# A change to a kernel

A Trainium2 kernel in Tile for eight cores. Each change is traced through the code before it is run; then its result is given, and at the end why.

## The reference

~~~python
import numpy as np
import jax
import jax.numpy as jnp
def _softmax(x, axis=-1):
    return jax.nn.softmax(x, axis=axis)
def _gelu(x):
    return jax.nn.gelu(x, approximate=True)
def _silu(x):
    return jax.nn.silu(x)
def _sigmoid(x):
    return jax.nn.sigmoid(x)
def _layernorm(x, axis=-1, eps=1e-05):
    m = jnp.mean(x, axis=axis, keepdims=True)
    v = jnp.var(x, axis=axis, keepdims=True)
    return (x - m) / jnp.sqrt(v + eps)
def _scatter_add(tgt, idx, src, axis=0):
    return tgt.at[idx].add(src)
def _segment_sum(src, seg, n):
    return jax.ops.segment_sum(src, seg, n)
kernel_name = 'mk_seq_postln_d1_jaxref_r4_7d7797'
def setup_float32(seed: int=0):
    np.random.seed(seed)
    _w = jnp.asarray
    def _L0_attn_setup():
        import jax, jax.numpy as jnp
        import numpy as np
        EMBED_DIM = 256
        NUM_HEADS = 16
        BLOCK_SIZE = 128
        GLOBAL_EVERY = 24
        def make_block_sparse_mask(seq_len):
            bi = jnp.arange(seq_len) // BLOCK_SIZE
            is_global = bi % GLOBAL_EVERY == 0
            allowed = (bi[:, None] == bi[None, :]) | is_global[:, None] | is_global[None, :]
            return jnp.where(allowed, 0.0, -jnp.inf).astype(jnp.float32)
        key = jax.random.key(0)
        k_x, k_w, k_wo = jax.random.split(key, 3)
        B, L, D = (1, 1024, EMBED_DIM)
        x = jax.random.normal(k_x, (B, L, D), dtype=jnp.float32)
        w_qkv = jax.random.normal(k_w, (3 * D, D), dtype=jnp.float32) * 0.02
        b_qkv = jnp.zeros((3 * D,), dtype=jnp.float32)
        w_out = jax.random.normal(k_wo, (D, D), dtype=jnp.float32) * 0.02
        b_out = jnp.zeros((D,), dtype=jnp.float32)
        return {'x': x, 'w_qkv': w_qkv, 'b_qkv': b_qkv, 'w_out': w_out, 'b_out': b_out}
    _L0_attn_in = _L0_attn_setup()
    def _L0_ffn_setup():
        import jax, jax.numpy as jnp
        import numpy as np
        B, S, D = (4, 128, 256)
        E, K, H = (64, 8, 64)
        ES, HS = (2, 512)
        key = jax.random.key(0)
        ks = jax.random.split(key, 8)
        scale = 0.02
        rn = lambda k, shape, s: jax.random.normal(k, shape, jnp.float32) * s
        return {'x': rn(ks[0], (B, S, D), 1.0), 'router_w': rn(ks[1], (D, E), scale), 'router_b': jnp.zeros((E,), jnp.float32), 'w1': rn(ks[2], (E, D, H), scale), 'b1': jnp.zeros((E, H), jnp.float32), 'w2': rn(ks[3], (E, H, D), scale), 'b2': jnp.zeros((E, D), jnp.float32), 'sw1': rn(ks[4], (ES, D, HS), scale), 'sb1': jnp.zeros((ES, HS), jnp.float32), 'sw2': rn(ks[5], (ES, HS, D), scale), 'sb2': jnp.zeros((ES, D), jnp.float32)}
    _L0_ffn_in = _L0_ffn_setup()
    _d = {'L0_attn_x': _L0_attn_in['x'], 'L0_attn_w_qkv': _L0_attn_in['w_qkv'], 'L0_attn_b_qkv': _L0_attn_in['b_qkv'], 'L0_attn_w_out': _L0_attn_in['w_out'], 'L0_attn_b_out': _L0_attn_in['b_out'], 'L0_ffn_router_w': _L0_ffn_in['router_w'], 'L0_ffn_router_b': _L0_ffn_in['router_b'], 'L0_ffn_w1': _L0_ffn_in['w1'], 'L0_ffn_b1': _L0_ffn_in['b1'], 'L0_ffn_w2': _L0_ffn_in['w2'], 'L0_ffn_b2': _L0_ffn_in['b2'], 'L0_ffn_sw1': _L0_ffn_in['sw1'], 'L0_ffn_sb1': _L0_ffn_in['sb1'], 'L0_ffn_sw2': _L0_ffn_in['sw2'], 'L0_ffn_sb2': _L0_ffn_in['sb2']}
    _x0 = _d['L0_attn_x']
    _d['L0_attn_x'] = jax.random.normal(jax.random.fold_in(jax.random.key(0), 1), (4, 1024, 256), dtype=_x0.dtype)
    del _x0
    return _d
def reference_float32(L0_attn_x, L0_attn_w_qkv, L0_attn_b_qkv, L0_attn_w_out, L0_attn_b_out, L0_ffn_router_w, L0_ffn_router_b, L0_ffn_w1, L0_ffn_b1, L0_ffn_w2, L0_ffn_b2, L0_ffn_sw1, L0_ffn_sb1, L0_ffn_sw2, L0_ffn_sb2):
    def _L0_attn_ref(x, w_qkv, b_qkv, w_out, b_out):
        import jax, jax.numpy as jnp
        import numpy as np
        EMBED_DIM = 256
        NUM_HEADS = 16
        BLOCK_SIZE = 128
        GLOBAL_EVERY = 24
        def make_block_sparse_mask(seq_len):
            bi = jnp.arange(seq_len) // BLOCK_SIZE
            is_global = bi % GLOBAL_EVERY == 0
            allowed = (bi[:, None] == bi[None, :]) | is_global[:, None] | is_global[None, :]
            return jnp.where(allowed, 0.0, -jnp.inf).astype(jnp.float32)
        B, L, D = x.shape
        H = NUM_HEADS
        hd = D // H
        mask = make_block_sparse_mask(L)
        qkv = x @ w_qkv.T + b_qkv
        q, k, v = jnp.split(qkv, 3, axis=-1)
        q = q.reshape(B, L, H, hd).transpose(0, 2, 1, 3)
        k = k.reshape(B, L, H, hd).transpose(0, 2, 1, 3)
        v = v.reshape(B, L, H, hd).transpose(0, 2, 1, 3)
        scale = 1.0 / jnp.sqrt(jnp.asarray(hd, dtype=x.dtype))
        scores = jnp.einsum('bhqd,bhkd->bhqk', q * scale, k) + mask
        attn = jax.nn.softmax(scores, axis=-1)
        out = jnp.einsum('bhqk,bhkd->bhqd', attn, v)
        out = out.transpose(0, 2, 1, 3).reshape(B, L, D)
        return out @ w_out.T + b_out
    def _L0_ffn_ref(x, router_w, router_b, w1, b1, w2, b2, sw1, sb1, sw2, sb2):
        import jax, jax.numpy as jnp
        import numpy as np
        B, S, D = (4, 128, 256)
        E, K, H = (64, 8, 64)
        ES, HS = (2, 512)
        b_, s_, d_ = x.shape
        xf = x.reshape(-1, d_)
        probs = jax.nn.softmax(xf @ router_w + router_b, axis=-1)
        tw, ti = jax.lax.top_k(probs, K)
        tw = tw / jnp.sum(tw, axis=-1, keepdims=True)
        def body(acc, p):
            W1, B1, W2, B2, e = p
            h = jax.nn.silu(xf @ W1 + B1) @ W2 + B2
            cw = jnp.sum(jnp.where(ti == e, tw, 0.0), axis=-1)
            return (acc + cw[:, None] * h, None)
        routed, _ = jax.lax.scan(body, jnp.zeros_like(xf), (w1, b1, w2, b2, jnp.arange(w1.shape[0])))
        def shared_mlp(W1, B1, W2, B2):
            return jax.nn.silu(xf @ W1 + B1) @ W2 + B2
        shared = jnp.sum(jax.vmap(shared_mlp)(sw1, sb1, sw2, sb2), axis=0)
        return (routed + shared).reshape(b_, s_, d_)
    x = L0_attn_x
    x = _layernorm(x + _L0_attn_ref(x, L0_attn_w_qkv, L0_attn_b_qkv, L0_attn_w_out, L0_attn_b_out), axis=-1)
    x = _layernorm(x + _L0_ffn_ref(x, L0_ffn_router_w, L0_ffn_router_b, L0_ffn_w1, L0_ffn_b1, L0_ffn_w2, L0_ffn_b2, L0_ffn_sw1, L0_ffn_sb1, L0_ffn_sw2, L0_ffn_sb2), axis=-1)
    return x
_drawn_inputs = setup_float32
def setup_float32(seed=0):
    import zlib
    import numpy as np
    out = dict(_drawn_inputs(seed))
    spreads = {'L0_attn_b_qkv': (0.0, 0.1),
     'L0_attn_b_out': (0.0, 0.1),
     'L0_ffn_router_b': (0.0, 0.401),
     'L0_ffn_b1': (0.0, 0.8),
     'L0_ffn_b2': (0.0, 0.1),
     'L0_ffn_sb1': (0.0, 0.1),
     'L0_ffn_sb2': (0.0, 0.1)}
    factors = {'L0_attn_w_qkv': 8.0, 'L0_ffn_w1': 6.144, 'L0_ffn_w2': 5.796}
    for name, (base, spread) in spreads.items():
        noise = np.random.default_rng([zlib.crc32(name.encode()), seed]).standard_normal(out[name].shape)
        drawn = base * np.exp(spread * noise) if base else spread * noise
        out[name] = jnp.asarray(drawn.astype(out[name].dtype))
    for name, factor in factors.items():
        out[name] = (out[name] * factor).astype(out[name].dtype)
    return out
def setup_inputs():
    return {k: jnp.asarray(v).astype(jnp.bfloat16) for k, v in setup_float32(0).items()}
def reference(**inputs):
    out = reference_float32(**{k: v.astype(jnp.float32) for k, v in inputs.items()})
    return jax.tree.map(lambda v: v.astype(jnp.bfloat16), out)
~~~

## The kernel

This version passes the check below. Parts that the changes do not touch are left out, as marked.

~~~python
import concourse.bass as bass
from concourse import mybir
F32 = mybir.dt.float32
BF16 = mybir.dt.bfloat16
F16 = mybir.dt.float16
AF = mybir.ActivationFunctionType
ALU = mybir.AluOpType
AX = mybir.AxisListType.X
ENG = mybir.EngineType
P = 128
def input_shard_spec():
    return {"L0_attn_x": (("core_a", "core_b"), None, None)}
def kernel(tc, ins, outs):
    nc = tc.nc
    out = outs[0]
    x = ins["L0_attn_x"][:, :, :].rearrange("o s d -> (o s) d")
    with (
        tc.sbuf_pool(name="const", bufs=1) as cp,
        tc.sbuf_pool(name="work", bufs=3) as wp,
        tc.psum_pool(name="psm", bufs=2) as psm,
        tc.psum_pool(name="pse", bufs=3) as pse,
        tc.psum_pool(name="pso", bufs=1) as pso,
        tc.manual_schedule(engines={ENG.SP, ENG.Pool}),
    ):
        ident = cp.tile([P, P], BF16, name="ident")
        warm = cp.tile([P, 512], BF16, name="warm")
# ... lines 27 to 31 left out
        brqk = cp.tile([36, 4, 32], BF16, name="brqk")
        nc.vector.memset(brqk[:], 0.0)
        nc.vector.memset(brqk[0:4, :, 16:17], 1.0)
        wTp = cp.tile([P, 2, 2, 16, 32], BF16, name="wTp")
        nc.vector.memset(wTp[:, :, :, :, 16:32], 0.0)
        hv = nc.vector.partition_id() % 2
        idf = cp.tile([P, P], F16, name="idf")
        ngp = cp.tile([P, 4, 4, 4, 32], F16, name="ngp")
        va = cp.tile([P, 8, 16, 17], F16, name="va")
        pXs = [cp.tile([P, 2, n, 2, P], F16, name=f"pX{i}") for i, n in enumerate((4, 4, 2, 2))]
        mhalf = cp.tile([P, 2], F32, name="mhalf")
        cwT = cp.tile([66, 512], BF16, name="cwT")
        xs = cp.tile([P, 8, 256], BF16, name="xs")
        xres0 = cp.tile([P, 256], BF16, name="xres0")
        xa = x.rearrange("(a r) d -> r a d", a=2)
        wqkv = cp.tile([P, 6, 256], BF16, name="wqkv")
        wo = cp.tile([P, 2, 256], BF16, name="wo")
        brow = cp.tile([40, P], BF16, name="brow")
        bvc = cp.tile([P, 2, 1], BF16, name="bvc")
        bo_row = cp.tile([1, 256], BF16, name="bo_row")
        rw = cp.tile([P, 2, 64], BF16, name="rw")
        rb_bc = cp.tile([P, 64], BF16, name="rb_bc")
        w1s = cp.tile([P, 2, 64, 64], BF16, name="w1s")
        w2s = cp.tile([P, 32, 256], BF16, name="w2s")
        sw1s = cp.tile([P, 2, 2, 512], BF16, name="sw1s")
        sw2s = cp.tile([P, 2, 4, 256], BF16, name="sw2s")
        b2s = cp.tile([66, 256], BF16, name="b2s")
        scr = cp.tile([P, 1], BF16, name="scr")
# ... lines 60 to 98 left out
        wTv = cp.tile([P, 2, 256], BF16, name="wTv")
        woT = cp.tile([P, 2, 256], BF16, name="woT")
        xT = cp.tile([P, 2, 1024], BF16, name="xT")
        xTo = cp.tile([P, 2, P], BF16, name="xTo")
        bcol = cp.tile([P, 40], F32, name="bcol")
        bqk = cp.tile([P, 8], F32, name="bqk")
        pw = pso.tile([P, 512], F32, name="pw", tag="o")
        for i in range(7):
            nc.tensor.matmul(pw[:], lhsT=warm[:, 0:P], rhs=warm[:], start=True, stop=True)
        pt = psm.tile([P, 2, 1024], BF16, name="pt", tag="m")
# ... lines 109 to 111 left out
        def w_copy(cp_, k):
            cp_(
                wTp[:, k, :, :, 0:16].rearrange("p s a d -> p (s a) d"),
                pt[:, k, 0:512].rearrange("p (a d) -> p a d", d=16),
            )
        def x_transposes(c):
            if c == 0:
                pxm = psm.tile([P, 2, 1024], BF16, name="px", tag="m")
                px = [pxm[:, 0, 0:512], pxm[:, 1, 0:512]]
            else:
                px = [pse.tile([P, 1024], BF16, name="pxe", tag="e")[:, 0:512] for _ in range(2)]
            for k in range(2):
                for t in range(4):
                    nc.tensor.transpose(
                        px[k][:, t * P : t * P + P], xs[:, c * 4 + t, k * P : k * P + P], ident[:]
                    )
            nc.scalar.copy(xT[:, 0, c * 512 : c * 512 + 512], px[0])
            nc.vector.tensor_copy(xT[:, 1, c * 512 : c * 512 + 512], px[1])
        w_copy(nc.scalar.copy, 0)
        w_copy(nc.vector.tensor_copy, 1)
        x_transposes(0)
        x_transposes(1)
        nc.scalar.copy(wTv[:, 0, :], pt[:, 0, 512:768])
        nc.scalar.copy(wTv[:, 1, :], pt[:, 1, 512:768])
        nc.vector.tensor_copy(
            xTo[:].rearrange("p k (a s r) -> p k a s r", a=2, s=1),
            xT[:, :, 0:256].rearrange("p k (a s r) -> p k a s r", a=2, s=2)[:, :, :, bass.ds(hv, 1), :],
        )
        pb_ = pso.tile([P, 1024], BF16, name="pb_", tag="o")
        nc.tensor.transpose(pb_[:, 0:36], brqk[:].rearrange("r j c -> r (j c)"), ident[0:36, 0:36])
        nc.vector.tensor_copy(bqk[:, 4:8], pb_[:, 0:4])
        nc.vector.tensor_scalar(bqk[:, 0:4], pb_[:, 32:36], 0.25, None, ALU.mult)
        qa = cp.tile([P, 4, 512], F16, name="qa")
        qb = cp.tile([P, 4, 512], F16, name="qb")
        kT = cp.tile([P, 4, 1024], F16, name="kT")
        kT8 = kT[:].rearrange("p u (t k) -> p u t k", k=P)
        def q_proj(u):
            pq = pse.tile([P, 512], F32, name="pq", tag="e")
            for k in range(2):
                lq = wTp[:, k, 0, 4 * u : 4 * u + 4, :].rearrange("p a d -> p (a d)")
                nc.tensor.matmul(
                    pq[:, 0:P], lhsT=lq, rhs=xTo[:, k, :], start=(k == 0), stop=False, skip_group_check=True
                )
                nc.tensor.matmul(
                    pq[:, P:512], lhsT=lq, rhs=xT[:, k, 256:640], start=False, stop=(k == 1), skip_group_check=True
                )
            nc.scalar.activation(qa[:, u, :], pq[:], AF.Identity, bias=bqk[:, u : u + 1], scale=0.25)
        def k_proj(u, c, eng=None):
            pk = pse.tile([P, 512], F32, name="pk", tag="e")
            for k in range(2):
                nc.tensor.matmul(
                    pk[:],
                    lhsT=wTp[:, k, 1, 4 * u : 4 * u + 4, :].rearrange("p a d -> p (a d)"),
# ... lines 165 to 169 left out
            if eng == "dve":
                nc.vector.tensor_scalar(kT[:, u, c * 512 : c * 512 + 512], pk[:], kb, None, ALU.add)
            else:
                nc.scalar.activation(kT[:, u, c * 512 : c * 512 + 512], pk[:], AF.Identity, bias=kb)
        def v_proj(c):
            pv = pse.tile([P, 2, 256], F32, name="pv", tag="e")
            for i in range(2):
                for k in range(2):
                    nc.tensor.matmul(
                        pv[:, i, :],
                        lhsT=xT[:, k, (2 * c + i) * P : (2 * c + i) * P + P],
# ... lines 181 to 183 left out
                    )
            nc.scalar.copy(
                va[:, 2 * c : 2 * c + 2, :, :].rearrange("p t a d -> p (t a) d")[:, :, 0:16],
                pv[:].rearrange("p t (a d) -> p (t a) d", d=16),
            )
        bvb = cp.tile([P, 2, P], BF16, name="bvb")
        bo2 = cp.tile([P, 256], F32, name="bo2")
        res = cp.tile([P, 4, 256], F32, name="res")
        ones = cp.tile([1, P], BF16, name="ones")
        nc.gpsimd.memset(ones[:], 1.0)
        nc.gpsimd.tensor_copy(bvb[:], bvc[:].to_broadcast([P, 2, P]))
        def side_consts():
            po = pse.tile([P, 1024], BF16, name="po", tag="e")
            for t in range(2):
                for k in range(2):
                    nc.tensor.transpose(
                        po[:, k * 256 + t * P : k * 256 + t * P + P], wo[:, t, k * P : k * P + P], ident[:]
                    )
            nc.scalar.copy(woT[:].rearrange("p k d -> p (k d)"), po[:, 0:512])
        def side_consts3():
            pbc = pse.tile([P, 1024], BF16, name="pbc", tag="e")
            nc.tensor.transpose(pbc[:, 0:40], brow[:], ident[0:40, 0:40])
            nc.vector.tensor_copy(bcol[:], pbc[:, 0:40])
        def side_consts2():
            pbv = pse.tile([P, 512], F32, name="pbv", tag="e")
            for k in range(2):
                nc.tensor.matmul(
                    pbv[:, 0:256], lhsT=bvb[:, k, :], rhs=woT[:, k, :], start=(k == 0), stop=False, skip_group_check=True
                )
            nc.tensor.matmul(pbv[:, 0:256], lhsT=ones[:], rhs=bo_row[:], start=False, stop=True, skip_group_check=True)
            nc.scalar.copy(bo2[:], pbv[:, 0:256])
            nc.gpsimd.tensor_tensor(res[:, 0, :], xres0[:], bo2[:], ALU.add)
            for t in range(1, 4):
                nc.gpsimd.tensor_tensor(res[:, t, :], xs[:, t + 1, :], bo2[:], ALU.add)
        mB = cp.tile([P, 2, 4, 2], F32, name="mB")
        mC = cp.tile([64, 2, 2, 4], F32, name="mC")
        ob = cp.tile([P, 4, 256], F16, name="ob")
        def max_steps(c, g):
            def far(jj, part, end=False):
                ka = 256 + 384 * part
                ps = psm.tile([P, 2, 512], F32, name="psx", tag="m")
                def mm(ui, j2):
                    r = (2 * jj + j2) * 32
                    nc.tensor.matmul(
                        ps[ui * 64 : ui * 64 + 64, j2, 0:384],
                        lhsT=qa[r : r + 32, 2 * g + ui, 0:64],
                        rhs=kT[r : r + 32, 2 * g + ui, ka : ka + 384],
                        start=True,
                        stop=True,
                        tile_position=(r, ui * 64),
                    )
                def fin():
                    nc.vector.tensor_reduce(
                        mB[:, g, 2 * jj : 2 * jj + 2, part], ps[:, :, 0:384], AX, ALU.max, negate=True
                    )
                    if end:
                        far_end()
                return [lambda ui=ui, j2=j2: mm(ui, j2) for ui in range(2) for j2 in range(2)], fin
            def far_end():
                nc.vector.tensor_tensor(mB[:, g, :, 0], mB[:, g, :, 0], mB[:, g, :, 1], ALU.min)
                for ui in range(2):
                    nc.vector.tensor_copy(mC[:, g, ui, :], mB[ui * 64 : ui * 64 + 64, g, :, 0])
            def near_end():
                nc.vector.tensor_tensor(
                    ngp[0:64, 2 * g : 2 * g + 2, 0, :, 16],
                    ngp[0:64, 2 * g : 2 * g + 2, 0, :, 16],
                    mC[:, g, :, :],
                    ALU.min,
                )
            def near(u, jj, end=False):
                ps = psm.tile([P, 2, 2, 256], F32, name="ps1", tag="m")
                def mm(t2, j2):
                    t = 2 * c + t2
                    r = (2 * jj + j2) * 32
                    nc.tensor.matmul(
                        ps[:, j2, t2, :].rearrange("p (a k) -> p a k", a=2),
                        lhsT=qa[r : r + 32, u, t * P : t * P + P],
                        rhs=kT8[r : r + 32, u, 0 : t + 2 : t + 1, :],
                        start=True,
                        stop=True,
                    )
                def fin():
                    nc.vector.tensor_reduce(
                        ngp[:, u, 2 * c : 2 * c + 2, 2 * jj : 2 * jj + 2, 16].rearrange("p t j -> p j t"),
                        ps[:],
                        AX,
                        ALU.max,
                        negate=True,
                    )
                    if end:
                        near_end()
                return [lambda t2=t2, j2=j2: mm(t2, j2) for t2 in range(2) for j2 in range(2)], fin
            u0, u1 = 2 * g, 2 * g + 1
            if c == 0:
                steps = [
                    lambda: near(u0, 0),
                    lambda: near(u0, 1),
                    lambda: near(u1, 0),
                    lambda: far(0, 0),
                    lambda: far(0, 1),
                    lambda: far(1, 0),
                    lambda: far(1, 1, True),
                    lambda: near(u1, 1, True),
                ]
                if g == 1:
                    steps = steps[3:7] + steps[0:3] + steps[7:]
                return steps
            return [lambda u=u, jj=jj: near(u, jj) for u in (u0, u1) for jj in range(2)]
        def weave(*parts, n=2):
            queues = [list(mms) for mms, _ in parts]
            while any(queues):
                for q in queues:
                    for f in q[0:n]:
                        f()
                    del q[0:n]
            for _, fin in parts:
                fin()
        def max_insert(c, g, by_dve=False):
            q = slice(c * 256, c * 256 + 256)
            if by_dve:
                pgt = psm.tile([P, 2, 2, P], F16, name="pgt", tag="m")
                for ui in range(2):
                    for t2 in range(2):
                        nc.tensor.transpose(
                            pgt[:, ui, t2, :], ngp[:, 2 * g + ui, 2 * c + t2, :, :].rearrange("p j c -> p (j c)"), idf[:]
                        )
                nc.vector.tensor_tensor(
                    qb[:, 2 * g : 2 * g + 2, q],
                    pgt[:].rearrange("p u t q -> p u (t q)"),
                    qa[:, 2 * g : 2 * g + 2, q],
                    ALU.add,
                )
                return
            pg = pse.tile([P, 2, 256], F32, name="pg", tag="e")
            for ui in range(2):
                u = 2 * g + ui
                nc.tensor.matmul(
                    pg[:, ui, :],
                    lhsT=idf[:],
                    rhs=qa[:, u, q],
                    start=(ui == 0),
                    stop=False,
                    skip_group_check=True,
                )
                for t2 in range(2):
                    nc.tensor.matmul(
                        pg[:, ui, t2 * P : t2 * P + P],
                        lhsT=ngp[:, u, 2 * c + t2, :, :].rearrange("p j c -> p (j c)"),
                        rhs=idf[:],
                        start=False,
                        stop=True,
                        skip_group_check=True,
                    )
            nc.scalar.copy(qb[:, 2 * g : 2 * g + 2, c * 256 : c * 256 + 256], pg[:])
        last_pT = [None]
        wide = [False]
        def scores(pieces, pX=None):
            w = sum(q1 - q0 for _, _, _, q0, q1 in pieces[0])
            if wide[0]:
                psw = psm.tile([P, 2, 512], F32, name="psw", tag="m")
                ps = [psw[:, j2, :] for j2 in range(2)]
            else:
                ps = [pse.tile([P, 512], F32, name="ps2", tag="e")[:] for _ in range(2)]
            if pX is None:
                pT = wp.tile([P, 2, 512], F16, name="pT", bufs=6)
                dst = [pT[:, j2, 0:w] for j2 in range(2)]
            else:
                pT = pX
                dst = [pX[:, j2, :, :, 0:64].rearrange("p k u q -> p (k u) q") for j2 in range(2)]
# ... lines 353 to 355 left out
            def mm(i, j2, off):
                j, u, kt, q0, q1 = pieces[j2][i]
                nc.tensor.matmul(
                    ps[j2][:, off : off + q1 - q0],
                    lhsT=kT[j * 32 : j * 32 + 32, u, kt * P : kt * P + P],
                    rhs=qb[j * 32 : j * 32 + 32, u, q0:q1],
                    start=True,
                    stop=True,
                )
            mms = []
            off = 0
            for i in range(len(pieces[0])):
                for j2 in range(2):
                    mms.append(lambda i=i, j2=j2, off=off: mm(i, j2, off))
                off += pieces[0][i][4] - pieces[0][i][3]
            def fin():
                if is_wide:
                    if pX is None:
                        nc.scalar.activation(pT[:, :, 0:w], psw[:, :, 0:w], AF.Exp)
                    else:
                        nc.scalar.activation(
                            pX[:].rearrange("p j k u q -> p j (k u) q")[:, :, :, 0:64],
# ... lines 378 to 387 left out
        def attend_steps(c, g):
            st = {}
            own = [(2 * c + t2 + 1, (2 * c + t2) * P) for t2 in range(2)]
            def views():
                if "pos" not in st:
                    pos = pso.tile([P, 512], F32, name="pos", tag="o")
                    st["pos"] = pos
                    st["pov"] = pos[:, 0:272].rearrange("p (t a d) -> p t a d", t=2, a=8)
                return st["pov"]
            def near_s(u, jj):
                st[u, jj], step = scores(
                    [
                        [(j, u, 0, c * 256, c * 256 + 256)] + [(j, u, kt, q0, q0 + P) for kt, q0 in own]
                        for j in (2 * jj, 2 * jj + 1)
                    ]
                )
                return step
            def near_v(u, jj):
                first = "pos" not in st
                pov = views()
                pA = st[u, jj]
                for j2 in range(2):
                    j = 2 * jj + j2
                    for t2 in range(2):
                        for i, kt in enumerate((0, own[t2][0])):
                            nc.tensor.matmul(
# ... lines 414 to 416 left out
                                start=first,
                                stop=False,
                                skip_group_check=True,
                            )
                            first = False
            def far_s(jj, kts):
                st["x", jj, kts], step = scores(
                    [
                        [(j, 2 * g + ui, kt, 0, 64) for kt in kts for ui in range(2)]
                        for j in (2 * jj, 2 * jj + 1)
                    ],
                    pXs[jj if len(kts) == 4 else 2 + jj],
                )
                return step
            def far_v(jj, kts):
                pov = views()
                pX = st["x", jj, kts]
                for j2 in range(2):
                    j = 2 * jj + j2
                    for i, kt in enumerate(kts):
                        for ui in range(2):
                            nc.tensor.matmul(
                                pov[:, 0, ui * 4 + j, :],
                                lhsT=pX[:, j2, i, ui, :],
                                rhs=va[:, kt, 4 * (2 * g + ui) + j, :],
                                start=False,
                                stop=False,
                                skip_group_check=True,
                            )
            def close():
                pov = views()
                rd = wp.tile([P, 2, 8], F32, name="rd")
                obv = ob[:, 2 * c : 2 * c + 2, g * P : g * P + P].rearrange("p t (a d) -> p t a d", d=16)
                nc.vector.reciprocal(rd[:], pov[:, :, :, 16])
                nc.vector.tensor_tensor(
                    obv, pov[:, :, :, 0:16], rd[:].unsqueeze(3).to_broadcast([P, 2, 8, 16]), ALU.mult
                )
            u0, u1 = 2 * g, 2 * g + 1
            order = [(u0, g if c == 0 else 1), (u0, 1 - g if c == 0 else 0), (u1, 1), (u1, 0)]
            if c == 0:
                order += [(1, (2, 3, 4, 5)), (0, (2, 3, 4, 5)), (1, (6, 7)), (0, (6, 7))]
            pairs = []
            for a, b in order:
                if isinstance(b, tuple):
                    pairs.append((lambda a=a, b=b: far_s(a, b), lambda a=a, b=b: far_v(a, b)))
                else:
                    pairs.append((lambda a=a, b=b: near_s(a, b), lambda a=a, b=b: near_v(a, b)))
            return pairs, close
        oT = cp.tile([P, 2, 512], F16, name="oT")
        x1 = cp.tile([P, 4, 256], F16, name="x1")
        x1T = cp.tile([P, 2, 512], F16, name="x1T")
        mine0 = cp.tile([P, 2, 256], BF16, name="mine0")
        every0 = cp.tile([P, 8, 2, 256], BF16, name="every0")
        mine1 = [cp.tile([P, 256], BF16, name=f"mine1{t2}") for t2 in range(2)]
        every1 = [cp.tile([P, 8, 256], BF16, name=f"every1{t2}") for t2 in range(2)]
        cwd = [nc.dram_tensor(f"cwd{c}", [64, 256], BF16) for c in range(2)]
        cwb = [cp.tile([P, 32, 256], BF16, name=f"cwb{c}") for c in range(2)]
        def layernorm(dst, y):
            n = y.shape[1]
            st = wp.tile([P, n, 6], F32, name=f"st{n}")
            mv = wp.tile([P, n, 2], F32, name=f"mv{n}")
            for i in range(n):
                nc.vector.bn_stats(st[:, i, :], y[:, i, :])
            for i in range(n):
                nc.vector.bn_aggr(mv[:, i, :], st[:, i, :])
            rs = wp.tile([P, n], F32, name=f"rs{n}")
            ve = wp.tile([P, n], F32, name=f"ve{n}")
            nc.vector.tensor_scalar(ve[:], mv[:, :, 1], 1e-5, None, ALU.add)
            nc.gpsimd.tensor_tensor(rs[:], ve[:], mhalf[:, 0:n], ALU.pow)
            def finish():
                for i in range(n):
                    nc.vector.tensor_scalar(
                        dst[:, i, :], y[:, i, :], mv[:, i, 0:1], rs[:, i : i + 1], ALU.subtract, ALU.mult
                    )
            return finish
        def post_steps(c):
            ts = (2 * c, 2 * c + 1)
            sl = slice(c * 256, c * 256 + 256)
            st = {}
            pool, tag = pse, "e"
            def p1():
                pto = pool.tile([P, 2, 2, P], F16, name="pto", tag=tag)
                for t in ts:
                    for k in range(2):
                        nc.tensor.transpose(pto[:, k, t % 2, :], ob[:, t, k * P : k * P + P], idf[:])
                nc.vector.tensor_copy(oT[:, :, sl], pto[:].rearrange("p k t q -> p k (t q)"))
            def p2():
                pa = pool.tile([P, 2, 256], F32, name="pa", tag=tag)
                for t in ts:
                    for k in range(2):
                        nc.tensor.matmul(
                            pa[:, t % 2, :],
                            lhsT=oT[:, k, t * P : t * P + P],
                            rhs=woT[:, k, :],
                            start=(t % 2 == 0 and k == 0),
                            stop=(k == 1),
                            skip_group_check=True,
                        )
                y = wp.tile([P, 2, 256], F32, name="y", bufs=1)
                nc.vector.tensor_tensor(y[:], pa[:], res[:, 2 * c : 2 * c + 2, :], ALU.add)
                st["norm"] = layernorm(x1[:, 2 * c : 2 * c + 2, :], y[:])
            def p3():
                ptx = pool.tile([P, 2, 2, P], F16, name="ptx", tag=tag)
                for t in ts:
                    for k in range(2):
                        nc.tensor.transpose(
                            ptx[:, k, t % 2, :], x1[:, t, :].rearrange("p (c k) -> p k c", k=2)[:, k, :], idf[:]
                        )
                nc.vector.tensor_copy(x1T[:, :, sl], ptx[:].rearrange("p k t q -> p k (t q)"))
            def r1():
                pl = pool.tile([P, 2, 64], F32, name="pl", tag=tag)
                for t2 in range(2):
                    t = 2 * c + t2
                    for k in range(2):
                        nc.tensor.matmul(
                            pl[:, t2, :],
                            lhsT=x1T[:, k, t * P : t * P + P],
# ... lines 534 to 537 left out
                lg = wp.tile([P, 2, 64], F32, name="lg", bufs=2)
                nc.vector.tensor_tensor(lg[:], pl[:], rb_bc[:].unsqueeze(1).to_broadcast([P, 2, 64]), ALU.add)
                m8 = wp.tile([P, 2, 8], F32, name="m8")
                for t2 in range(2):
                    nc.vector.max(m8[:, t2, :], lg[:, t2, :])
                dl = wp.tile([P, 2, 64], F32, name="dl", bufs=2)
                nc.vector.tensor_tensor(dl[:], lg[:], m8[:, :, 0:1].to_broadcast([P, 2, 64]), ALU.subtract)
                z = wp.tile([P, 2, 64], F32, name="z", bufs=2)
                for t2 in range(2):
                    nc.vector.match_replace(z[:, t2, :], m8[:, t2, :], lg[:, t2, :], -3.0e38)
                sel = wp.tile([P, 2, 64], F32, name="sel", bufs=2)
                nc.vector.tensor_tensor(sel[:], z[:], lg[:], ALU.not_equal)
                st["dl"], st["sel"] = dl, sel
            def r2():
                sel = st["sel"]
                th = wp.tile([P, 2, 64], F32, name="th", bufs=2)
                nc.scalar.activation(th[:], st["dl"][:], AF.Tanh, scale=0.5)
                de = wp.tile([P, 2, 64], F32, name="de", bufs=2)
                nc.vector.tensor_scalar(de[:], th[:], -1.0, 1.0, ALU.mult, ALU.add)
                nc.vector.reciprocal(de[:], de[:])
                em = wp.tile([P, 2, 64], F32, name="em", bufs=2)
                nc.vector.scalar_tensor_tensor(em[:], th[:], 1.0, sel[:], ALU.add, ALU.mult)
                sm = wp.tile([P, 2], F32, name="sm")
                for t2 in range(2):
# ... lines 562 to 564 left out
                rc = wp.tile([P, 2], F32, name="rc")
                nc.vector.reciprocal(rc[:], sm[:])
                cw = wp.tile([P, 2, 64], BF16, name="cw")
# ... lines 568 to 570 left out
            def r3():
                pc = pse.tile([P, 2, P], BF16, name="pc", tag="e")
                for t2 in range(2):
                    nc.tensor.transpose(pc[0:64, t2, :], st["cw"][:, t2, :], ident[:])
                nc.vector.tensor_copy(
                    cwT[0:64, c * 256 : c * 256 + 256], pc[0:64, :, :].rearrange("p t q -> p (t q)")
# ... lines 577 to 579 left out
                for m0, m1 in ((0, 4), (4, 16), (16, 32)):
                    for e in range(2):
                        nc.sync.dma_start(
                            out=cwb[c][e * 64 : e * 64 + 64, m0:m1, :], in_=cv[e, m0:m1, :].partition_broadcast(64)
                        )
            return [p1, p2, p3, r1, r2, r3, lambda: st["norm"]()]
        def ffn_steps(c):
            sl = slice(c * 256, c * 256 + 256)
            st = {}
            last = c == 1
            def one(grp):
                shared = grp < 2
                ph = psm.tile([P, 4, 256], F32, name="ph", tag="m")
                for i in range(4):
                    mi = 4 * (grp - 2) + i
                    for k in range(2):
                        if shared:
                            lhsT = sw1s[:, grp, k, i * P : i * P + P]
                        else:
                            lhsT = w1s[:, k, 2 * mi : 2 * mi + 2, :].rearrange("p e h -> p (e h)")
                        nc.tensor.matmul(ph[:, i, :], lhsT=lhsT, rhs=x1T[:, k, sl], start=(k == 0), stop=(k == 1))
                hs = wp.tile([P, 4, 256], BF16, name="hs", bufs=10)
                for i in range(4):
# ... lines 603 to 605 left out
            def mul(grp):
                if grp >= 2:
                    hs = st[grp]
                    m0 = 4 * (grp - 2)
                    n = 2 if last and grp == 9 else 4
                    for i in range(0, 4, n):
                        nc.vector.tensor_tensor(
                            hs[:, i : i + n, :], hs[:, i : i + n, :], cwb[c][:, m0 + i : m0 + i + n, :], ALU.mult
                        )
            def two(grp, tiles=(0, 1)):
                if grp == 0:
                    if c == 0:
                        acc = pso.tile([P, 2, 256], F32, name="acc", tag="o")
                        st["acc"] = [acc[:, 0, :], acc[:, 1, :]]
                        st["all"] = acc
                    else:
                        st["acc"] = [pse.tile([P, 256], F32, name=f"acc{t2}", tag="e")[:] for t2 in range(2)]
                acc = st["acc"]
                for t2 in tiles:
                    for i in range(4):
                        w2 = sw2s[:, grp, i, :] if grp < 2 else w2s[:, 4 * (grp - 2) + i, :]
                        nc.tensor.matmul(
                            acc[t2],
                            lhsT=st[grp][:, i, t2 * P : t2 * P + P],
                            rhs=w2,
                            start=(grp == 0 and i == 0 and (t2 == 0 or c == 1)),
                            stop=(grp == 9 and i == 3),
                            skip_group_check=True,
                        )
                    if grp == 2:
                        t = 2 * c + t2
                        nc.tensor.matmul(
                            acc[t2],
                            lhsT=cwT[:, t * P : t * P + P],
                            rhs=b2s[:],
                            start=False,
                            stop=False,
                            skip_group_check=True,
                        )
                    if grp == 1 and c == 1:
                        nc.tensor.matmul(
                            acc[t2], lhsT=idf[:], rhs=x1[:, 2 + t2, :], start=False, stop=False, skip_group_check=True
                        )
            def close(t2=None):
                if c == 0:
                    z2 = wp.tile([P, 2, 256], F32, name="y", bufs=1)
                    nc.vector.tensor_tensor(z2[:], st["all"][:], x1[:, 0:2, :], ALU.add)
                    layernorm(mine0[:], z2[:])()
                else:
                    layernorm(mine1[t2][:].unsqueeze(1), st["acc"][t2].unsqueeze(1))()
            return [lambda i=i: one(i) for i in range(10)], [lambda i=i: mul(i) for i in range(10)], two, close
        of = out[:, :, :].rearrange("b s d -> (b s) d")
        o4 = of.rearrange("(r t p) d -> p r t d", r=8, t=4)
# ... lines 659 to 682 left out
        v_proj(2)
        v_proj(3)
        pA = post_steps(0)
        pB = post_steps(1)
        eat, closes = [], {}
        for c, g in ((0, 0), (0, 1), (1, 0), (1, 1)):
            pairs, close = attend_steps(c, g)
            eat += pairs
            closes[len(eat) - 1] = close
        fill = {
            17: [side_consts3],
            6: [lambda: max_insert(0, 1)],
            11: [lambda: max_insert(1, 0)],
            13: [lambda: max_insert(1, 1, True)],
            19: [pA[0]],
            21: [pA[1]],
        }
        with tc.manual_schedule():
            weave(mx[8]())
            weave(mx[9]())
            side_consts()
            max_insert(0, 0)
            side_consts2()
            weave(mx[10]())
            nc.scalar.activation(scr[:], warm[:, 0:1], AF.Exp)
            done = 0
            def values(n):
                nonlocal done
                while done <= n:
                    eat[done][1]()
                    if done in closes:
                        closes[done]()
                    done += 1
            for i in range(14):
                parts = [eat[i][0]()]
                if i > 0:
                    parts.insert(0, mx[10 + i]())
                weave(*parts, n=16 if i < 2 else 2)
                values({10: 7, 11: 7, 12: 9, 13: 11}.get(i, i - 3))
                for f in fill.get(i, []):
                    f()
            for i in range(14, 24, 2):
# ... lines 725 to 729 left out
                for f in fill.get(i + 1, []):
                    f()
                values(12 if i == 14 else i - 1)
            pT_last = last_pT[0]
            nc.scalar.activation(scr[:], pT_last[:, 0, 0:1], AF.Silu)
            pA[6]()
            pA[2]()
            while done < 24:
                eat[done][1]()
                done += 1
            pw2 = psm.tile([P, 512], F32, name="pw2", tag="m")
            nc.tensor.matmul(pw2[:], lhsT=warm[:, 0:P], rhs=warm[:], start=True, stop=True)
            closes[23]()
        with tc.manual_schedule(), tc.collective(
            replica_groups=[list(range(8))], shared_outs=[every0[:], every1[0][:], every1[1][:]], sems=3
        ) as cc:
            recv = cc.sems
            oneA, mulA, twoA, closeA = ffn_steps(0)
            oneB, mulB, twoB, closeB = ffn_steps(1)
            one = oneA + oneB
            mul = mulA + mulB
            two = [lambda i=i: twoA(i) for i in range(10)] + [lambda i=i: twoB(i) for i in range(6)]
            before = {0: [pA[3], pA[4]], 2: [pB[0]], 3: [pA[5], pB[1]]}
            after = {3: [two[0]], 4: [two[1]], 5: [mul[2], pB[2], mul[3]], 6: [two[2], pB[3]]}
# ... lines 754 to 788 left out
~~~

## The check

Each version is built for the chip and then run in the instruction-level simulator with its race detector on. The run must end, and the outputs must be finite and agree with the reference within bounds. A version can fail by a data race, a semaphore race, a deadlock, NaN or inf, wrong values, a read of memory that it has not written, or a refusal by the build. The simulator fills memory that was never written with NaN and refuses most reads of bytes that still belong to an earlier tile. Tile gives a tile its slot at its first write; tiles of one tag take their slots in the order in which the code first writes them, while other ready work may be reordered; a deadlock over slots is found when the kernel is built.

## Change 1, to the kernel above

~~~diff
--- before.py
+++ after.py
@@ -205,21 +205,27 @@
             nc.tensor.transpose(pbc[:, 0:40], brow[:], ident[0:40, 0:40])
             nc.vector.tensor_copy(bcol[:], pbc[:, 0:40])
         def side_consts2():
-            pbv = pse.tile([P, 512], F32, name="pbv", tag="e")
-            for k in range(2):
-                nc.tensor.matmul(
-                    pbv[:, 0:256], lhsT=bvb[:, k, :], rhs=woT[:, k, :], start=(k == 0), stop=False, skip_group_check=True
-                )
-            nc.tensor.matmul(pbv[:, 0:256], lhsT=ones[:], rhs=bo_row[:], start=False, stop=True, skip_group_check=True)
-            nc.scalar.copy(bo2[:], pbv[:, 0:256])
-            nc.gpsimd.tensor_tensor(res[:, 0, :], xres0[:], bo2[:], ALU.add)
-            for t in range(1, 4):
-                nc.gpsimd.tensor_tensor(res[:, t, :], xs[:, t + 1, :], bo2[:], ALU.add)
+            def part(n):
+                if n == 0:
+                    st["pbv"] = pso.tile([P, 512], F32, name="pbv", tag="o")
+                pbv = st["pbv"]
+                if n < 2:
+                    nc.tensor.matmul(
+                        pbv[:, 0:256], lhsT=bvb[:, n, :], rhs=woT[:, n, :], start=(n == 0), stop=False, skip_group_check=True
+                    )
+                    return
+                nc.tensor.matmul(pbv[:, 0:256], lhsT=ones[:], rhs=bo_row[:], start=False, stop=True, skip_group_check=True)
+                nc.vector.tensor_copy(bo2[:], pbv[:, 0:256])
+                nc.gpsimd.tensor_tensor(res[:, 0, :], xres0[:], bo2[:], ALU.add)
+                for t in range(1, 4):
+                    nc.gpsimd.tensor_tensor(res[:, t, :], xs[:, t + 1, :], bo2[:], ALU.add)
+            st = {}
+            return [lambda n=n: part(n) for n in range(3)]
         mB = cp.tile([P, 2, 4, 2], F32, name="mB")
         mC = cp.tile([64, 2, 2, 4], F32, name="mC")
         ob = cp.tile([P, 4, 256], F16, name="ob")
         def max_steps(c, g):
-            def far(jj, part, end=False):
+            def far(jj, part):
                 ka = 256 + 384 * part
                 ps = psm.tile([P, 2, 512], F32, name="psx", tag="m")
                 def mm(ui, j2):
@@ -236,11 +242,10 @@
                     nc.vector.tensor_reduce(
                         mB[:, g, 2 * jj : 2 * jj + 2, part], ps[:, :, 0:384], AX, ALU.max, negate=True
                     )
-                    if end:
-                        far_end()
                 return [lambda ui=ui, j2=j2: mm(ui, j2) for ui in range(2) for j2 in range(2)], fin
             def far_end():
                 nc.vector.tensor_tensor(mB[:, g, :, 0], mB[:, g, :, 0], mB[:, g, :, 1], ALU.min)
+            def far_end2():
                 for ui in range(2):
                     nc.vector.tensor_copy(mC[:, g, ui, :], mB[ui * 64 : ui * 64 + 64, g, :, 0])
             def near_end():
@@ -250,7 +255,7 @@
                     mC[:, g, :, :],
                     ALU.min,
                 )
-            def near(u, jj, end=False):
+            def near(u, jj, end=()):
                 ps = psm.tile([P, 2, 2, 256], F32, name="ps1", tag="m")
                 def mm(t2, j2):
                     t = 2 * c + t2
@@ -270,23 +275,18 @@
                         ALU.max,
                         negate=True,
                     )
-                    if end:
-                        near_end()
+                    for f in end:
+                        f()
                 return [lambda t2=t2, j2=j2: mm(t2, j2) for t2 in range(2) for j2 in range(2)], fin
             u0, u1 = 2 * g, 2 * g + 1
             if c == 0:
-                steps = [
-                    lambda: near(u0, 0),
-                    lambda: near(u0, 1),
-                    lambda: near(u1, 0),
-                    lambda: far(0, 0),
-                    lambda: far(0, 1),
-                    lambda: far(1, 0),
-                    lambda: far(1, 1, True),
-                    lambda: near(u1, 1, True),
-                ]
-                if g == 1:
-                    steps = steps[3:7] + steps[0:3] + steps[7:]
+                fars = [lambda jj=jj, part=part: far(jj, part) for jj in range(2) for part in range(2)]
+                if g == 0:
+                    steps = [lambda: near(u0, 0), lambda: near(u0, 1)] + fars
+                    steps += [lambda: near(u1, 0, (far_end,)), lambda: near(u1, 1, (far_end2, near_end))]
+                else:
+                    steps = fars + [lambda: near(u0, 0, (far_end,)), lambda: near(u0, 1, (far_end2,))]
+                    steps += [lambda: near(u1, 0), lambda: near(u1, 1, (near_end,))]
                 return steps
             return [lambda u=u, jj=jj: near(u, jj) for u in (u0, u1) for jj in range(2)]
         def weave(*parts, n=2):
@@ -499,22 +499,24 @@
                 for t in ts:
                     for k in range(2):
                         nc.tensor.transpose(pto[:, k, t % 2, :], ob[:, t, k * P : k * P + P], idf[:])
+                p2a()
                 nc.vector.tensor_copy(oT[:, :, sl], pto[:].rearrange("p k t q -> p k (t q)"))
+            def p2a():
+                st["pa"] = pool.tile([P, 2, 256], F32, name="pa", tag=tag)
+                nc.vector.tensor_copy(st["pa"][:], res[:, 2 * c : 2 * c + 2, :])
             def p2():
-                pa = pool.tile([P, 2, 256], F32, name="pa", tag=tag)
+                pa = st["pa"]
                 for t in ts:
                     for k in range(2):
                         nc.tensor.matmul(
                             pa[:, t % 2, :],
                             lhsT=oT[:, k, t * P : t * P + P],
                             rhs=woT[:, k, :],
-                            start=(t % 2 == 0 and k == 0),
+                            start=False,
                             stop=(k == 1),
                             skip_group_check=True,
                         )
-                y = wp.tile([P, 2, 256], F32, name="y", bufs=1)
-                nc.vector.tensor_tensor(y[:], pa[:], res[:, 2 * c : 2 * c + 2, :], ALU.add)
-                st["norm"] = layernorm(x1[:, 2 * c : 2 * c + 2, :], y[:])
+                st["norm"] = layernorm(x1[:, 2 * c : 2 * c + 2, :], pa[:])
             def p3():
                 ptx = pool.tile([P, 2, 2, P], F16, name="ptx", tag=tag)
                 for t in ts:
@@ -689,20 +691,23 @@
             pairs, close = attend_steps(c, g)
             eat += pairs
             closes[len(eat) - 1] = close
+        bias = side_consts2()
         fill = {
+            0: [bias[0]],
+            1: [bias[1]],
+            2: [bias[2]],
             17: [side_consts3],
             6: [lambda: max_insert(0, 1)],
             11: [lambda: max_insert(1, 0)],
-            13: [lambda: max_insert(1, 1, True)],
+            15: [lambda: max_insert(1, 1, True)],
             19: [pA[0]],
             21: [pA[1]],
         }
         with tc.manual_schedule():
             weave(mx[8]())
             weave(mx[9]())
+            max_insert(0, 0)
             side_consts()
-            max_insert(0, 0)
-            side_consts2()
             weave(mx[10]())
             nc.scalar.activation(scr[:], warm[:, 0:1], AF.Exp)
             done = 0
@@ -737,8 +742,6 @@
             while done < 24:
                 eat[done][1]()
                 done += 1
-            pw2 = psm.tile([P, 512], F32, name="pw2", tag="m")
-            nc.tensor.matmul(pw2[:], lhsT=warm[:, 0:P], rhs=warm[:], start=True, stop=True)
             closes[23]()
         with tc.manual_schedule(), tc.collective(
             replica_groups=[list(range(8))], shared_outs=[every0[:], every1[0][:], every1[1][:]], sems=3
~~~

### Trace

1. The diff, in order.
 - `side_consts2`: becomes three parts; `pbv` moves from `pse` tag "e" to `pso` tag "o" (bufs=1); the `bo2` copy moves from ScalarE to VectorE.
 - `far`, `far_end`, `far_end2`, `near`: the reductions of `mB` and the copies into `mC` move from the last far step into `near` steps.
 - `steps`: a new order for g=0, the same order for g=1, still 8 steps each.
 - `p1`/`p2a`/`p2`: VectorE writes `res` into the new PSUM tile `pa` (tag "e"), and the four matmuls then run with `start=False`; `y` is gone and layernorm reads `pa`.
 - `fill`: `bias[0..2]` go to trips 0, 1 and 2; `max_insert(1, 1, True)` goes from 13 to 15.
 - `max_insert(0, 0)` now precedes `side_consts()`; `pw2` and its matmul are removed.

2. `pbv` on tag "o". Could the single slot be held against `pos`, giving a deadlock? The earlier tiles of "o" are `pw` and `pb_`, and `pb_` is read into `bqk` earlier. `bias[0]` runs in the fill of trip 0 and writes `pbv` first. `bias[2]` runs in the fill of trip 2, with its read `nc.vector.tensor_copy(bo2[:], pbv[:, 0:256])`. The first `views()` comes from `values(i - 3)`: trip 0 gives -3, trip 2 gives -1, trip 3 gives 0. So `pos` is first written at trip 3, after the last reader of `pbv` in code order, and there is no cycle.

3. Sources of `pbv`. `woT` is written by `side_consts()` before the loop, `bvb` and `ones` by gpsimd earlier. Parts 0 and 1 use n as k, so start holds at n=0 only, and part 2 adds the bias row. `st` in `side_consts2` is a local dict, assigned before any part is called. `bo2` is ready in trip 2, and `res` in SBUF feeds `p2a` at fill 19. All of these bytes have a writer ahead of the read.

4. Max steps. Does `far_end` still follow all four far reductions? For g=0 the list is near, near, four fars (indices 2 to 5), near with `(far_end,)` at 6, near with `(far_end2, near_end)` at 7. For g=1 it is fars at 0 to 3, near with `far_end` at 4, `far_end2` at 5, plain near at 6, `near_end` at 7. `fin` performs its own reduce into `ngp` before `for f in end`, so `near_end` finds the near maximum of u1, jj=1 written. u0's are earlier in both lists, and `mC` precedes its use. The arithmetic is the same as before.

5. Do the inserts come after their steps? `mx[8]` to `mx[15]` are c=0, g=1 by the count of 8 per c=0 group. Trip i weaves `mx[10 + i]` for i>0, so `mx[15]` is at trip 5 and `max_insert(0, 1)` at trip 6. `mx[23]` is at trip 13; `max_insert(1, 1, True)` at trip 15 precedes its consumer, eat[20] and later. `max_insert(0, 0)` needs no product of `side_consts`. These orders hold.

6. Operand legality of the seed. `nc.vector.tensor_copy(st["pa"][:], res[:, 2 * c : 2 * c + 2, :])` is an F32 VectorE write of 2x256x4 = 2048 bytes, one whole bank per partition. A 4-byte VectorE write to PSUM is allowed, and bn_stats reads PSUM as `close` for c=1 already has it doing. `st["pa"]` is set in `p1` before `p2`.

7. Does `start=False` add onto the seed? The Trainium skill's PSUM page says that VectorE writes neither set nor clear the written-bits, and that a matmul without the first flag adds where the bit is set and overwrites where it is clear. The new flags are `start=False` on all four matmuls, so everything depends on the bits left in the bank by its previous tenant.

8. The tenant for c=0. Tag "e" has three slots. In trips 12 and 13, `scores` with `wide[0]` False takes two `ps2` tiles each. Then come `pbc` (fill 17), `pto` (fill 19) and `pa`. The line that sets `wide` and lines 725 to 729 are left out, so both cases are tried.
 - Wide from trip 14: the order is ps2(13, j2=0), ps2(13, j2=1), `pbc`, `pto`, `pa`. Three back from `pa` is ps2(13, j2=1).
 - Not wide: trips 18 and 19 put four more `ps2` tiles between `pbc` and `pto`, and three back is again a `ps2` tile.

9. Bits in that `ps2` tile. eat[13] is index 5 of group (0,1), the pair `(0, (2, 3, 4, 5))`, a far step: 4 kts x 2 ui = 8 pieces of 64 columns. Each matmul is `start=True, stop=True`. Each clears the bits of the whole bank over its quadrants and sets only its own 64 columns. After the last one (off=448), bits are set for columns 448 to 511 alone. In a near step the pieces are 256, 128 and 128, leaving only 384 to 511 set.

10. Can a fully set tenant be under `pa` instead? `pg` of `max_insert(1, 0)` (fill 11) does leave all 512 bits set, since only ui=0 starts. After it come at least four `ps2` tiles, `pbc` and `pto` with `wide` False up to trip 13. `pg` is not three back. If `wide` had been set before the loop, `pbc` and `pto` alone would separate them; no printed line does so.

11. Following `p2` for c=0: t=0, k=0 writes `pa` columns 0 to 255 with bits clear: the seed is overwritten and the bits become set. k=1 adds properly. For t=1, columns 256 to 447 are overwritten likewise and 448 to 511 add to the seed. So row tile 0 holds only the attention projection, without `x + bo2`. `layernorm(x1[...], pa[:])` normalises that instead of the residual sum.

12. c=1 as a check on chance. The printed order calls `pA[2]` (`ptx`), `pA[3]` (`pl`), then `pB[0]` (`pto`, `pa`). Three back from this `pa` is `ptx`, filled by 2-byte transposes, which clear the bank's bits, and the skill's measurement has them setting none on their outputs. Left-out lines may add tiles. On the printed order this seed is lost too.

13. Remaining: dropping `pw2` removes a matmul whose result has no printed reader; `y` is still used by `close` for c=0. Slots of "e" while `pa` is held from fill 19 onward: two stay free for `ps2` or others.

14. Weighing. The moved constants, the max chain and the `pso` slot come out ordered. The certain fault on the printed lines is the seed in `pa`: written by VectorE, then overwritten wherever the written-bit is clear, on every schedule. Values stay finite, since the projection alone is a normal fp32 number and layernorm keeps it bounded, but the residual and output bias are missing for most columns. The expected outcome is wrong values. The remaining doubt is the unseen setting of `wide`, which might put `pg` under the first `pa`.

Verdict before the run: it gives wrong values (chance of passing: 7 in 100).

### Result

The version gave wrong values.

~~~text
AssertionError: relative error 9.127063e-01 > 2e-2
assert 0.9127062698487364 < 0.02
~~~

## Trying a fix

Step 11 found it: `p2` overwrites most of the `res` seed in `pa` under clear written-bits, so the error is 0.9127 against the bound 0.02. The bits must be set before VectorE writes; `p2a` serves both values of `c`.

~~~diff
--- before.py
+++ after.py
@@ -504,4 +504,12 @@
             def p2a():
                 st["pa"] = pool.tile([P, 2, 256], F32, name="pa", tag=tag)
+                nc.tensor.matmul(
+                    st["pa"][:].rearrange("p t d -> p (t d)"),
+                    lhsT=warm[:, 0:P],
+                    rhs=warm[:],
+                    start=True,
+                    stop=True,
+                    skip_group_check=True,
+                )
                 nc.vector.tensor_copy(st["pa"][:], res[:, 2 * c : 2 * c + 2, :])
             def p2():
~~~

The matmul from `warm` covers 128 partitions and all 512 columns of the bank, so every bit is set. VectorE then replaces its data with `res` and leaves the bits, and four matmuls add. No tile is added, and overlapping writes stay ordered. The new risk is that TensorE now takes the slot first and waits for its former readers, which stand earlier in the code. A second hidden numeric fault is the smaller doubt. Chance of passing: 88 in 100.

The patched version passed the check.

The pass confirms that setting the bits before the VectorE write is enough; the patched version was not run on a chip. The patch cures the fault for both values of `c` and keeps the seed. It adds one TensorE matmul for each `pa`, and the seed copy now waits for it. The run does not show which tile lay under `pa`, and the forecast's "former readers, which stand earlier in the code" rests partly on left-out lines.

## Why change 1 failed

The rule that decides is the Trainium skill's PSUM page: VectorE writes leave the written-bits alone, and a matmul without the first flag adds only where the bit is set. Before the change, `start=(t % 2 == 0 and k == 0)` cleared the bank's written-bits, not its data, so the projection began afresh, and `res` was added afterwards into `y` in SBUF. By that page the trn2 chip overwrites the seed in the same way, so a chip would be harmed too.

The trace in hindsight. The forecast of wrong values was right. Step 7 decided it, with steps 9 and 12 supplying the bits of the likely tenants. The "on every schedule" of step 14 claims more than steps 8 to 12 show, since they take the slots of tag "e" to be reused in turn.

Steps 8, 10 and 11 rest on left-out lines that set `wide`; the 448 of step 11 holds only for the wide case, and 384 replaces it in the other. Step 12 also supposes that no left-out line adds a tile of the tag.

The patched version differs from the failing one only in setting the bits, so its pass settles that clear bits were the fault; it does not tell which tenant lay under either `pa`. The changes that steps 2 to 5 closed stand in the patched version, as do the PSUM operands of step 6 and the removal of `pw2` in step 13. No second fault showed.

To carry over. When a change seeds a PSUM tile from VectorE and drops the first-matmul flag, work out which written-bits the bank's previous tenant leaves. On trn2 a seed is overwritten wherever a bit is clear, which is harmless only where the seed is zero. One cure is a matmul over the whole tile before the seed is written, which sets the bits; another is to add the seed after the matmuls, as the kernel did before the change.
